# Transformer block: patch embedding, grouped-query attention and ternary gated feed-forward

A Trainium2 kernel in raw Bass, and a series of changes to it. Each change is traced through the code, then its result is given.

The kernel embeds 512 patch tokens in four tiles of 128 rows, adds one shared class row, and runs normalisation, rotary grouped-query attention, an output projection and a ternary-weight gated feed-forward layer. Each engine has one straight instruction stream: the tensor engine fills eight PSUM banks, the vector and scalar engines empty them, the GpSimd engine handles powers, rotary sums, softmax shifts and rounding, and queues move the data. Tiles, projections and feed-forward steps are unrolled as calls such as mix(t), rotate(s) and gate_up(k). Buffers such as rc, rs, pT, oT and xqT have two slots chosen by index parity, and banks are reused between stages. Beyond each stream's own order, all ordering comes from counting semaphores, each raised by an instruction and awaited with wait_ge, including waits between instructions of one engine.

## The inputs

The reference program's inputs, by name, type and shape:

~~~text
x: float32 [32, 3, 64, 64]
cls_tok: float32 [1, 1, 256]
L0_tok_W: float32 [256, 768]
L0_tok_b: float32 [256]
L0_tok_pos_emb: float32 [16, 256]
L0_attn_Wq: float32 [256, 1024]
L0_attn_Wk: float32 [256, 256]
L0_attn_Wv: float32 [256, 256]
L0_attn_Wo: float32 [1024, 256]
L0_ffn_w_gate: float32 [1024, 256]
L0_ffn_w_up: float32 [1024, 256]
L0_ffn_w_down: float32 [256, 1024]
~~~

## The kernel

This version passes the check below. Parts that the changes do not touch are left out, as marked.

~~~python
from contextlib import ExitStack
import concourse.bass as bass
from concourse import mybir
ALU = mybir.AluOpType
ACT = mybir.ActivationFunctionType
F32 = mybir.dt.float32
F32R = mybir.dt.float32r
BF16 = mybir.dt.bfloat16
AX_X = mybir.AxisListType.X
P = 128
B = 32
N = 16
S = N + 1
C = 256
CC = C // P
IN_FEAT = 768
FC = IN_FEAT // P
G, R, D = 4, 4, 64
HD = D // 2
INNER = 1024
IC = INNER // P
TOK = B * N
TILES = TOK // P
TI = P // N
PAIRS = TI // 2
HALF = TOK // 2
GK = G * S
EPS = 1e-5
MASKED = -1e30
MAGIC = 1.5 * 2.0 ** 23
QMAX = 127.0
SCALE = float(D) ** -0.5
XQ_BANK = (3, 0, 0, 0, 0)
DOWN_BANK = (7, 7, 1, 7, 1)
ORDER = (0, 1, 2, 3, 4)
BY_TILE = 3
WARM = 9
def build(nc, xT, w_tok, tok_b, pos, cls_tok, wq, wk, wv, wo, w_gate, w_up, w_down,
          cos_t, sin_t, mask_t, eye_f, out):
    with ExitStack() as ctx:
        def sb(name, shape, dt=F32):
            return ctx.enter_context(nc.sbuf_tensor(name, shape, dt))
        def sem(name):
            return ctx.enter_context(nc.semaphore(name))
        def share(*uses):
            sets, largest = [], 0
            for use in uses:
                with ExitStack() as until:
                    sets.append([until.enter_context(nc.sbuf_tensor(*t)) for t in use])
# ... lines 50 to 118 left out
        v_dram = nc.dram_tensor("v_scratch", [TOK + 1, C], F32, kind="Internal").ap()
        bank = [ctx.enter_context(nc.psum_tensor(f"bank{i}", [P, 512], F32)) for i in range(8)]
# ... lines 121 to 134 left out
        var_ready, rstd_ready, y_ready = sem("var_ready"), sem("rstd_ready"), sem("y_ready")
        yT_psum, yT_ready, yT_lo_ready = sem("yT_psum"), sem("yT_ready"), sem("yT_lo_ready")
        w_hi_ready, w_lo_ready = sem("w_hi_ready"), sem("w_lo_ready")
        v_psum, v_ready = sem("v_psum"), sem("v_ready")
        kc_psum, kc_copied = sem("kc_psum"), sem("kc_copied")
        vT_psum, vT_ready = sem("vT_psum"), sem("vT_ready")
        proj_psum, proj_read, roped = sem("proj_psum"), sem("proj_read"), sem("roped")
        kcls_placed, k_rotated, k_placed = sem("kcls_placed"), sem("k_rotated"), sem("k_placed")
        abs_done, tot_psum, wm_ready, tern_ready = (sem(n) for n in (
            "abs_done", "tot_psum", "wm_ready", "tern_ready"))
        wscale_ready, lifted, rounded = sem("wscale_ready"), sem("lifted"), sem("rounded")
        wo_summed = sem("wo_summed")
        s_psum, s_read, smax_ready, shifted, exp_done = (sem(n) for n in (
            "s_psum", "s_read", "smax_ready", "shifted", "exp_done"))
        srec_ready, probs_ready, pT_psum, pT_ready = (sem(n) for n in (
            "srec_ready", "probs_ready", "pT_psum", "pT_ready"))
        o_psum, oT_ready, a_psum, h1_ready = (sem(n) for n in (
            "o_psum", "oT_ready", "a_psum", "h1_ready"))
        var2_ready, rstd2_ready, xq_ready, xqT_psum, xqT_ready = (sem(n) for n in (
            "var2_ready", "rstd2_ready", "xq_ready", "xqT_psum", "xqT_ready"))
        gate_psum = sem("gate_psum")
        gu_psum, sg_ready, g2_ready, g2m_ready, g2q_ready, g2T_psum, g2T_ready = (sem(n) for n in (
            "gu_psum", "sg_ready", "g2_ready", "g2m_ready", "g2q_ready", "g2T_psum", "g2T_ready"))
        g2q_last, g2T_last = sem("g2q_last"), sem("g2T_last")
        scale1_ready, scale2_ready = sem("scale1_ready"), sem("scale2_ready")
        d_psum, out_ready = sem("d_psum"), sem("out_ready")
        block = ctx.enter_context(nc.Block())
        def rows(t):
            return 1 if t == 0 else P
        def tcols(t):
            return slice((t - 1) * P, t * P)
        def three(hi_lo, w_hi_lo):
            (hi, lo), (w_hi, w_lo) = hi_lo, w_hi_lo
            return (hi, w_hi), (hi, w_lo), (lo, w_hi)
        def combined(s):
            return s - s // (R + 1)
        ALL = range(TILES + 1)
        PATCH = range(1, TILES + 1)
        @block.sync
        def _(sp):
# ... lines 175 to 184 left out
            for c in range(2):
                sp.dma_start(wq_sb[:, :, 2 * c:2 * c + 2, :, :], wq[:, :, 2 * c:2 * c + 2, :, :])\
                    .then_inc(ld_wq[c], 16)
            sp.dma_start(wo_sb[:, :, :, :], wo).then_inc(ld_wo, 16)
            sp.dma_start(raw["gate"][:, :], w_gate).then_inc(ld_gate, 16)
            sp.dma_start(raw["up"][:, :], w_up).then_inc(ld_up, 16)
# ... lines 191 to 198 left out
            for g in range(G):
                sp.dma_start(vb[g * S:g * S + 1, :, g * D:(g + 1) * D],
                             v_dram[TOK:TOK + 1, g * D:(g + 1) * D].unsqueeze(1)
                             .broadcast_to([1, B, D])).then_inc(vb_loaded[0], 16)
            for half in range(2):
                bs = slice(half * B // 2, (half + 1) * B // 2)
# ... lines 205 to 217 left out
        def _(pe):
            def transpose_y(t):
                pe.wait_ge(y_ready, t + 1)
                if t == 2:
                    pe.wait_ge(yT_ready, 1)
                elif t >= 3:
                    pe.wait_ge(yT_lo_ready, t - 2)
                n = rows(t)
                for c in range(CC):
# ... lines 227 to 229 left out
            def values(t):
                if t >= 2:
                    pe.wait_ge(v_ready, t - 1)
                if t == 3:
                    pe.wait_ge(kc_copied, 1)
                if t == 0:
                    pe.wait_ge(yT_ready, 1)
                    for c in range(CC):
                        last = nc.tensor.matmul(bank[6][0:1, 0:C], yT_cls[:, c, :], wv_sb[:, c, :],
                                                start=c == 0, stop=c == CC - 1)
                    last.then_inc(v_psum, 1)
                    return
                pe.wait_ge(w_lo_ready, 1)
                pe.wait_ge(yT_ready, t + 1)
                for i, (y, w) in enumerate(three((yT_hi, yT_lo), (wv_hi, wv_lo))):
                    if i == 2:
                        pe.wait_ge(yT_lo_ready, t)
                    for c in range(CC):
                        last = nc.tensor.matmul(bank[6 + t % 2][:, 0:C], y[:, c, tcols(t)].bitcast(F32R),
                                                w[:, c, :].bitcast(F32R),
                                                start=i == 0 and c == 0, stop=i == 2 and c == CC - 1)
                last.then_inc(v_psum, 1)
            def project(s):
                half, r = divmod(s, R + 1)
                w_parts = (wk_hi, wk_lo) if r == 0 else \
                    (wq_hi[:, :, r - 1, :, :], wq_lo[:, :, r - 1, :, :])
                if s < 4:
                    pe.wait_ge(h_ready, s + 1)
                else:
                    pe.wait_ge(proj_read, s - 3)
                pe.wait_ge(w_lo_ready, r + 2)
                pe.wait_ge(yT_ready, 3 + 2 * half)
                for j in range(2):
                    for i, (y, w) in enumerate(three((yT_hi, yT_lo), w_parts)):
                        if i == 2:
                            pe.wait_ge(yT_lo_ready, 2 + 2 * half)
                        for c in range(CC):
                            last = nc.tensor.matmul(bank[s % 4][:, j * HALF:(j + 1) * HALF],
                                                    w[:, c, j, :].bitcast(F32R),
                                                    y[:, c, half * HALF:(half + 1) * HALF].bitcast(F32R),
                                                    start=i == 0 and c == 0, stop=i == 2 and c == CC - 1)
                last.then_inc(proj_psum, 1)
            def scores(t):
                half = (t - 1) // 2
                pe.wait_ge(k_placed, half + 1)
                pe.wait_ge(roped, R * (half + 1))
                if t == 1:
                    pe.wait_ge(kcls_placed, 1)
                if t <= 2:
                    pe.wait_ge(yT_lo_ready, 2 + t)
                else:
                    pe.wait_ge(s_read, t - 2)
                for b in range(TI):
                    img, row = (t - 1) * TI + b, b % 2 * D
                    for j in range(2):
                        last = nc.tensor.matmul(
                            bank[4 + t % 2][row:row + D, b // 2 * GK:(b // 2 + 1) * GK],
                            qr[:, j, img, :, :].rearrange("p r n -> p (r n)"), kb[:, j, img, :],
                            start=j == 0, stop=j == 1)
                last.then_inc(s_psum, 1)
            def transpose_probs(t, free):
                pe.wait_ge(*free)
                pe.wait_ge(probs_ready, t)
                for pr in range(PAIRS):
                    last = nc.tensor.transpose(bank[6][0:GK, pr * P:(pr + 1) * P],
                                               ex[:, t - 1, pr * GK:(pr + 1) * GK], eyef[:, :])
                last.then_inc(pT_psum, 1)
            def mix(t, pairs=(0, 1), xq_before=0):
                if xq_before:
                    pe.wait_ge(xqT_ready, xq_before)
                pe.wait_ge(pT_ready, t)
                if t == 1:
                    pe.wait_ge(vb_loaded[0], 16 * G)
                if t % 2:
                    pe.wait_ge(vb_loaded[1 + t // 2], 16 * G)
                for gp in pairs:
                    if t == 1:
                        pe.wait_ge(proj_read, 9 + gp)
                    else:
                        pe.wait_ge(oT_ready, 2 * t - 3 + gp)
                    for b in range(TI):
                        last = nc.tensor.matmul(
                            bank[gp][:, b * D:(b + 1) * D],
                            vb[:, (t - 1) * TI + b, gp * P:(gp + 1) * P],
                            pT[:, t % 2, b * D:(b + 1) * D], start=True, stop=True)
                    last.then_inc(o_psum, 1)
            def attend_out(t, free):
                pe.wait_ge(*free)
                if t == 0:
                    pe.wait_ge(wo_summed, R - 1)
                    pe.wait_ge(vT_ready, 1)
                    for gp in range(2):
                        last = nc.tensor.matmul(bank[7][0:1, 0:C], vT[:, gp:gp + 1], wo_sum[:, gp, :],
                                                start=gp == 0, stop=gp == 1)
                else:
                    for k in range(2 * R):
                        if k % R == 0:
                            pe.wait_ge(oT_ready, 2 * t - 1 + k // R)
                        last = nc.tensor.matmul(bank[7][:, 0:C], oT[:, t % 2, k // R, k % R, :],
                                                wo_sb[:, k // R, k % R, :],
                                                start=k == 0, stop=k == 2 * R - 1)
                last.then_inc(a_psum, 1)
            def transpose_xq(k, free):
                pe.wait_ge(*free)
                pe.wait_ge(xq_ready, k + 1)
                n = rows(ORDER[k])
                for c in range(CC):
                    last = nc.tensor.transpose(bankb[XQ_BANK[k]][:, c * P:c * P + n],
                                               xq[0:n, k % 2, c * P:(c + 1) * P], eyeb[0:n, 0:n])
                last.then_inc(xqT_psum, 1)
            def gate_up(k):
                n = rows(ORDER[k])
                pe.wait_ge(xqT_ready, k + 1)
                if k == 0:
                    pe.wait_ge(proj_read, 8)
                    pe.wait_ge(tern_ready, 4)
                for half in range(2):
                    if k:
                        pe.wait_ge(g2_ready, 2 * k + half - 1)
                    elif half:
                        pe.wait_ge(s_read, TILES)
                    for i, name in enumerate(("gate", "up")):
                        for c in range(CC):
                            col = c * INNER + half * 512
                            last = nc.tensor.matmul(bank[2 + 2 * half + i][0:n, :],
                                                    xqT[:, k % 2, c, 0:n],
                                                    tern[name][:, col:col + 512],
                                                    start=c == 0, stop=c == CC - 1)
                        last.then_inc(gu_psum if i else gate_psum, 1)
            def transpose_g2(k, free):
                pe.wait_ge(*free)
                n = rows(ORDER[k])
                for half in range(2):
                    pe.wait_ge(g2q_ready, 2 * k + half + 1)
                    for c in range(half * IC // 2, (half + 1) * IC // 2):
                        last = nc.tensor.transpose(bankb[6][:, c * P:c * P + n],
                                                   g2q[0:n, k % 2, c * P:(c + 1) * P], eyeb[0:n, 0:n])
                    last.then_inc(g2T_psum, 1)
# ... lines 368 to 377 left out
            def down(k, free):
                pe.wait_ge(*free)
                n = rows(ORDER[k])
                if k == 0:
                    pe.wait_ge(tern_ready, 6)
                for c in range(IC):
                    if c == IC // 2 and k == TILES:
                        pe.wait_ge(g2T_last, 1)
                    elif c % (IC // 2) == 0:
                        pe.wait_ge(g2T_ready, 2 * k + 1 + c // (IC // 2))
                    last = nc.tensor.matmul(bank[DOWN_BANK[k]][0:n, 0:C], g2T[:, k % 2, c, 0:n],
                                            tern["down"][:, c * C:(c + 1) * C],
                                            start=c == 0, stop=c == IC - 1)
                last.then_inc(d_psum, 1)
# ... lines 392 to 431 left out
            pe.wait_ge(v_ready, 4)
            for gp in range(2):
                last = nc.tensor.transpose(bank[7][:, gp:gp + 1], v_sb[0:1, 0, gp * P:(gp + 1) * P],
                                           eyef[0:1, 0:1])
            last.then_inc(vT_psum, 1)
# ... lines 437 to 443 left out
                .then_inc(tot_psum, 1)
            project(7)
            scores(2)
            project(8)
            transpose_probs(1, (v_ready, TILES + 1))
            project(9)
            mix(1, pairs=(0,))
            attend_out(0, (wm_ready, 1))
            mix(1, pairs=(1,))
            scores(3)
            transpose_probs(2, (pT_ready, 1))
            scores(4)
            pe.wait_ge(ld_wo, 16)
            pe.wait_ge(const_ready, 4)
            attend_out(1, (h1_ready, 1))
            transpose_xq(0, (proj_read, 9))
            mix(2, pairs=(0,))
            gate_up(0)
            mix(2, pairs=(1,))
            transpose_probs(3, (pT_ready, 2))
            transpose_xq(1, (oT_ready, 3))
            attend_out(2, (h1_ready, 2))
            mix(3, pairs=(0,), xq_before=2)
            gate_up(1)
            mix(3, pairs=(1,))
            transpose_xq(2, (oT_ready, 5))
            attend_out(3, (h1_ready, 3))
            transpose_g2(0, (pT_ready, 3))
            gate_up(2)
            transpose_probs(4, (g2T_ready, 2))
            down(0, (h1_ready, 4))
            mix(4, pairs=(0,), xq_before=3)
            transpose_g2(1, (pT_ready, 4))
            mix(4, pairs=(1,))
            transpose_xq(3, (oT_ready, 7))
            down(1, (out_ready, 1))
            gate_up(3)
            transpose_g2(2, (g2T_ready, 4))
            attend_out(4, (out_ready, 2))
            down(2, (oT_ready, 8))
            transpose_g2(3, (g2T_ready, 6))
# ... lines 485 to 490 left out
        def _(dve):
            links = [0]
            def link(ins):
                links[0] += 1
                ins.then_inc(dve_link, 1)
                dve.wait_ge(dve_link, links[0])
            def variance(t):
                n = rows(t)
                st = stats[0:n, t, 0, :]
                if t:
                    dve.wait_ge(embedded, t)
                    nc.vector.tensor_tensor(h_sb[:, t, :], bank[t - 1][:, 0:C], posb[:, :], ALU.add)\
                        .then_inc(h_ready, 1)
                    dve.wait_ge(h_ready, t)
                link(nc.vector.bn_stats(st[:, 0:6], h_sb[0:n, t, :]))
                link(nc.vector.bn_aggr(st[:, 6:8], st[:, 0:6]))
                nc.vector.tensor_scalar(rstd[0:n, t, 0, 0:1], st[:, 7:8], EPS, None, ALU.add)\
                    .then_inc(var_ready, 1)
            def norm1(t):
                n = rows(t)
                dve.wait_ge(rstd_ready, t + 1)
                if t >= 2:
                    dve.wait_ge(yT_psum, t - 1)
                nc.vector.tensor_scalar(y_sb[0:n, t % 2, :], h_sb[0:n, t, :], stats[0:n, t, 0, 6:7],
                                        rstd[0:n, t, 0, 1:2], ALU.subtract, ALU.mult)\
                    .then_inc(y_ready, 1)
            def copy_yT_lo(t):
                dve.wait_ge(yT_ready, t + 1)
                nc.vector.tensor_tensor(yT_lo[:, :, tcols(t)].bitcast(F32R),
                                        bank[4 + t % 2][:, 0:C].rearrange("p (c n) -> p c n", c=CC),
                                        yT_hi[:, :, tcols(t)], ALU.subtract).then_inc(yT_lo_ready, 1)
            def rotate(s):
                dve.wait_ge(proj_psum, s + 1)
                if s >= 2 and combined(s - 2):
                    dve.wait_ge(roped, combined(s - 2))
                if s >= 2 and (s - 2) % (R + 1) == 0:
                    dve.wait_ge(k_rotated, (s - 2) // (R + 1) + 1)
                x = bank[s % 4][:, :].rearrange("p (a n) -> p a n", n=N)
                for dst, tab in ((rc, cos_sb), (rs, sin_sb)):
                    last = nc.vector.tensor_tensor(
                        dst[:, s % 2, :, :].rearrange("p j (b n) -> p (j b) n", n=N), x,
                        tab[:, :].unsqueeze(1).broadcast_to([P, 2 * HALF // N, N]), ALU.mult)
                last.then_inc(proj_read, 1)
                if s % (R + 1):
                    return
                half = s // (R + 1)
                dve.wait_ge(proj_read, s + 1)
                if half:
                    dve.wait_ge(k_placed, half)
                nc.vector.tensor_tensor(kr[:, 0, :], rc[:, s % 2, 0, :], rs[:, s % 2, 1, :],
                                        ALU.subtract)
                nc.vector.tensor_tensor(kr[:, 1, :], rs[:, s % 2, 0, :], rc[:, s % 2, 1, :],
                                        ALU.add).then_inc(k_rotated, 1)
            def sum_wo(r):
                if r == 1:
                    dve.wait_ge(ld_wo, 16)
                else:
                    dve.wait_ge(wo_summed, r - 1)
                nc.vector.tensor_tensor(wo_sum[:, :, :], wo_sb[:, :, 0, :] if r == 1 else wo_sum[:, :, :],
                                        wo_sb[:, :, r, :], ALU.add).then_inc(wo_summed, 1)
            def mask_scores(t):
                dve.wait_ge(s_psum, t)
                v = sc[:, t - 1, :].rearrange("p (a k) -> p a k", k=S)
                nc.vector.tensor_tensor(
                    v, bank[4 + t % 2][:, 0:PAIRS * GK].rearrange("p (a k) -> p a k", k=S),
                    mask_sb[:, :].unsqueeze(1).broadcast_to([P, PAIRS * G, S]), ALU.add)\
                    .then_inc(s_read, 1)
                dve.wait_ge(s_read, t)
                nc.vector.tensor_reduce(smax[:, t - 1, :], v, AX_X, ALU.max).then_inc(smax_ready, 1)
            def sum_exps(t):
                dve.wait_ge(exp_done, t)
                link(nc.vector.tensor_reduce(ssum[:, t - 1, :],
                                             ex[:, t - 1, :].rearrange("p (a k) -> p a k", k=S),
                                             AX_X, ALU.add))
                nc.vector.reciprocal(srec[:, t - 1, :], ssum[:, t - 1, :]).then_inc(srec_ready, 1)
            def norm2(k):
                t = ORDER[k]
                n = rows(t)
                st = stats[0:n, t, 1, :]
                z = q1[0:n, t, :]
                dve.wait_ge(a_psum, k + 1)
                nc.vector.tensor_tensor(h_sb[0:n, t, :], bank[7][0:n, 0:C], h_sb[0:n, t, :], ALU.add)\
                    .then_inc(h1_ready, 1)
                dve.wait_ge(h1_ready, k + 1)
                link(nc.vector.bn_stats(st[:, 0:6], h_sb[0:n, t, :]))
                link(nc.vector.bn_aggr(st[:, 6:8], st[:, 0:6]))
                nc.vector.tensor_scalar(rstd[0:n, t, 1, 0:1], st[:, 7:8], EPS, None, ALU.add)\
                    .then_inc(var2_ready, 1)
                link(nc.vector.tensor_scalar(dx[0:n, k % 2, :], h_sb[0:n, t, :], st[:, 6:7], None,
                                             ALU.subtract))
                link(nc.vector.tensor_reduce(z[:, 0:1], dx[0:n, k % 2, :], AX_X, ALU.max,
                                             apply_absolute_value=True))
                dve.wait_ge(rstd2_ready, k + 1)
                r = rstd[0:n, t, 1, 1:2]
                link(nc.vector.tensor_scalar(z[:, 1:2], z[:, 0:1], r, 1e-5, ALU.mult, ALU.max))
                link(nc.vector.reciprocal(z[:, 2:3], z[:, 1:2]))
                link(nc.vector.tensor_scalar(z[:, 3:4], z[:, 2:3], QMAX, r, ALU.mult, ALU.mult))
                link(nc.vector.tensor_scalar(xm[0:n, k % 2, :], dx[0:n, k % 2, :], z[:, 3:4], MAGIC,
                                             ALU.mult, ALU.add))
                if k >= 2:
                    dve.wait_ge(xqT_psum, k - 1)
                nc.vector.tensor_scalar(xq[0:n, k % 2, :], xm[0:n, k % 2, :], -MAGIC, None, ALU.add)\
                    .then_inc(xq_ready, 1)
                nc.vector.tensor_tensor(z[:, 4:6], z[:, 1:2].broadcast_to([n, 2]), wdq[0:n, 0:2], ALU.mult)\
                    .then_inc(scale1_ready, 1)
            def gate_product(k):
# ... lines 597 to 599 left out
                for half in range(2):
                    dve.wait_ge(gu_psum, 2 * k + half + 1)
                    dve.wait_ge(sg_ready, 2 * k + half + 1)
                    g = g2[0:n, k % 2, half * 512:(half + 1) * 512]
# ... lines 604 to 620 left out
            def quantise_last():
                h, z = slice(0, 512), q1[:, ORDER[TILES], :]
                dve.wait_ge(scale2_ready, TILES + 1)
                dve.wait_ge(g2q_ready, 2 * TILES - 1)
                link(nc.vector.tensor_scalar(g2m[:, h], g2[:, 0, h], z[:, 3:4], MAGIC, ALU.mult, ALU.add))
                dve.wait_ge(g2T_psum, 2 * TILES - 3)
                nc.vector.tensor_scalar(g2q[:, 0, h], g2m[:, h], -MAGIC, None, ALU.add)\
                    .then_inc(g2q_last, 1)
            def copy_last_g2T():
                dve.wait_ge(g2T_psum, 2 * TILES + 2)
                dve.wait_ge(d_psum, TILES - 1)
                nc.vector.tensor_copy(g2T[:, 0, IC // 2:, :],
                                      bankb[2][:, 0:512].rearrange("p (c n) -> p c n", c=IC // 2))\
                    .then_inc(g2T_last, 1)
            def finish(k):
                t = ORDER[k]
                n = rows(t)
                dve.wait_ge(d_psum, k + 1)
                nc.vector.scalar_tensor_tensor(out=o_sb[0:n, t, :], in0=bank[DOWN_BANK[k]][0:n, 0:C],
                                               scalar=q1[0:n, t, 7:8], in1=h_sb[0:n, t, :],
                                               op0=ALU.mult, op1=ALU.add).then_inc(out_ready, 1)
            def clip(i, half):
                v = tern[("gate", "up", "down")[i]][:, half * INNER:(half + 1) * INNER]
                dve.wait_ge(rounded, 2 * i + half + 1)
                nc.vector.tensor_scalar(v, v, 1.0, -1.0, ALU.min, ALU.max).then_inc(tern_ready, 1)
# ... lines 646 to 650 left out
            variance(0)
            norm1(0)
            nc.vector.memset(vb[:, 0:B // 2, :], 0.0).then_inc(vb_zero, 1)
            dve.wait_ge(ld_pos, 16)
            dve.wait_ge(ld_b, 16)
            link(nc.vector.tensor_tensor(posb[:, :], pos_sb[:, :], b_sb[:, :], ALU.add))
            variance(1)
            variance(2)
            norm1(1)
            variance(3)
            norm1(2)
            copy_yT_lo(1)
            variance(4)
            copy_yT_lo(2)
            norm1(3)
            norm1(4)
            dve.wait_ge(ld_tab, 48)
            rotate(0)
            copy_yT_lo(3)
            dve.wait_ge(kc_psum, 1)
            nc.vector.tensor_copy(kcls[:, :], bank[7][:, 0:2]).then_inc(kc_copied, 1)
            rotate(1)
            copy_yT_lo(4)
            sum_wo(1)
            rotate(2)
            sum_wo(2)
            rotate(3)
            dve.wait_ge(vT_psum, 1)
            nc.vector.tensor_copy(vT[:, :], bank[7][:, 0:2]).then_inc(vT_ready, 1)
            rotate(4)
            rotate(5)
            rotate(6)
            sum_wo(3)
            mask_scores(1)
            dve.wait_ge(tot_psum, 1)
            nc.vector.tensor_scalar(wm[:, :], bank[7][:, 0:3], 1.0 / (C * INNER), 1e-5,
                                    ALU.mult, ALU.max).then_inc(wm_ready, 1)
            dve.wait_ge(wm_ready, 1)
            nc.vector.reciprocal(wscale[:, :], wm[:, :]).then_inc(wscale_ready, 1)
            link(nc.vector.tensor_scalar(wdq[:, :], wm[:, :], 1.0 / QMAX, None, ALU.mult))
            rotate(7)
            sum_exps(1)
            mask_scores(2)
            rotate(8)
            rotate(9)
            sum_exps(2)
            clip(0, 0)
            clip(0, 1)
            norm2(0)
            mask_scores(3)
            clip(1, 0)
            sum_exps(3)
            mask_scores(4)
            clip(1, 1)
            sum_exps(4)
            norm2(1)
            gate_product(0)
            product_scale(0)
            norm2(2)
            clip(2, 0)
            clip(2, 1)
            gate_product(1)
            product_scale(1)
            norm2(3)
            finish(0)
            gate_product(2)
# ... lines 717 to 719 left out
            product_scale(3)
            norm2(4)
            finish(2)
            finish(3)
# ... lines 724 to 729 left out
        def _(act):
            def copy_yT(t):
                act.wait_ge(yT_psum, t + 1)
                v = bank[4 + t % 2][:, 0:C].rearrange("p (c n) -> p c n", c=CC)
                if t == 0:
                    nc.scalar.copy(yT_cls[:, :, :], v[:, :, 0:1]).then_inc(yT_ready, 1)
                else:
                    nc.scalar.copy(yT_hi[:, :, tcols(t)].bitcast(F32R), v).then_inc(yT_ready, 1)
            def split_hi(w, hi, loaded):
                act.wait_ge(loaded, 16)
                nc.scalar.copy(hi.bitcast(F32R), w).then_inc(w_hi_ready, 1)
            def copy_v(t):
                act.wait_ge(v_psum, t + 1)
                nc.scalar.copy(v_sb[0:rows(t), t, :], bank[6 + t % 2][0:rows(t), 0:C])\
                    .then_inc(v_ready, 1)
            def place_keys(half):
                act.wait_ge(kb_zero, 1)
                act.wait_ge(k_rotated, half + 1)
                bs = slice(half * B // 2, (half + 1) * B // 2)
                for j in range(2):
                    for g in range(G):
                        ps = slice(g * HD, (g + 1) * HD)
                        last = nc.scalar.copy(kb[ps, j, bs, g * S + 1:(g + 1) * S],
                                              kr[ps, j, :].rearrange("p (b n) -> p b n", n=N))
                last.then_inc(k_placed, 1)
            def lift_weights(i, half):
                v = raw[("gate", "up", "down")[i]][:, half * INNER:(half + 1) * INNER]
                nc.scalar.activation(v, v, ACT.Identity, scale=wscale[:, i:i + 1], bias=magic[:, 0:1])\
                    .then_inc(lifted, 1)
            def round_weights(i, half):
                name = ("gate", "up", "down")[i]
                cols = slice(half * INNER, (half + 1) * INNER)
                act.wait_ge(lifted, 2 * i + half + 1)
                nc.scalar.activation(tern[name][:, cols], raw[name][:, cols], ACT.Identity,
                                     bias=magic[:, 1:2]).then_inc(rounded, 1)
            def exps(t):
                act.wait_ge(shifted, t)
                nc.scalar.activation(ex[:, t - 1, :], sc[:, t - 1, :], ACT.Exp, scale=SCALE)\
                    .then_inc(exp_done, 1)
            def copy_pT(t):
                act.wait_ge(pT_psum, t)
                if t >= 3:
                    act.wait_ge(o_psum, t - 2)
                nc.scalar.copy(pT[:, t % 2, :], bank[6][0:GK, :]).then_inc(pT_ready, 1)
            def copy_oT(t, pairs=(0, 1)):
                if t >= 3:
                    act.wait_ge(a_psum, ORDER.index(t - 2) + 1)
                for gp in pairs:
                    act.wait_ge(o_psum, 2 * t - 1 + gp)
                    nc.scalar.copy(
                        oT[:, t % 2, gp, :, :].rearrange("p r (b n) -> p b r n", n=N),
                        bank[gp][:, :].rearrange("p (b r n) -> p b r n", r=R, n=N))\
                        .then_inc(oT_ready, 1)
            def copy_xqT(k):
                act.wait_ge(xqT_psum, k + 1)
                if k >= 2:
                    act.wait_ge(gu_psum, 2 * k - 2)
                n = rows(ORDER[k])
                v = bankb[XQ_BANK[k]][:, 0:C].rearrange("p (c n) -> p c n", c=CC)
                nc.scalar.copy(xqT[:, k % 2, :, 0:n], v[:, :, 0:n]).then_inc(xqT_ready, 1)
            def silu(k):
                t = ORDER[k]
                n = rows(t)
                act.wait_ge(scale1_ready, k + 1)
                for half in range(2):
                    act.wait_ge(gate_psum, 2 * k + half + 1)
                    if k >= 2:
                        act.wait_ge(g2_ready, 2 * k + half - 3)
                    nc.scalar.activation(sg[0:n, k % 2, half * 512:(half + 1) * 512],
                                         bank[2 + 2 * half][0:n, :], ACT.Silu,
                                         scale=q1[0:n, t, 4:5]).then_inc(sg_ready, 1)
            def lift_product(k, halves=(0, 1)):
                t = ORDER[k]
                n = rows(t)
                act.wait_ge(scale2_ready, k + 1)
                for half in halves:
                    cols = slice(half * 512, (half + 1) * 512)
                    if k:
                        act.wait_ge(g2q_ready, 2 * k + half - 1)
                    nc.scalar.activation(g2m[0:n, cols], g2[0:n, k % 2, cols], ACT.Identity,
                                         scale=q1[0:n, t, 3:4], bias=magic[0:n, 0:1])\
                        .then_inc(lifted, 1)
            def copy_g2T(k, halves=(0, 1)):
                act.wait_ge(g2T_psum, 2 * k + len(halves))
                if k >= 2:
                    act.wait_ge(d_psum, k - 1)
                n = rows(ORDER[k])
                v = bankb[6].rearrange("p (c n) -> p c n", c=IC)
                for half in halves:
                    cs = slice(half * IC // 2, (half + 1) * IC // 2)
                    nc.scalar.copy(g2T[:, k % 2, cs, 0:n], v[:, cs, 0:n]).then_inc(g2T_ready, 1)
            act.dma_start(wtok_sb[:, 0, :], w_tok[0]).then_inc(ld_x[0], 16)
            act.dma_start(eyef[:, :], eye_f).then_inc(ld_eyef, 16)
            act.dma_start(h_sb[0:1, 0, :], cls_tok).then_inc(ld_cls, 16)
            act.dma_start(b_sb[:, :], tok_b.broadcast_to([P, C])).then_inc(ld_b, 16)
            split_hi(wv_sb[:, :, :], wv_hi[:, :, :], ld_wv)
            copy_yT(0)
# ... lines 827 to 833 left out
            copy_v(2)
            copy_yT(3)
            copy_yT(4)
            place_keys(0)
            copy_v(3)
            copy_v(4)
            act.wait_ge(kc_copied, 1)
            for j in range(2):
                for g in range(G):
                    ps = slice(g * HD, (g + 1) * HD)
                    last = nc.scalar.copy(kb[ps, j, :, g * S], kcls[ps, j:j + 1].broadcast_to([HD, B]))
            last.then_inc(kcls_placed, 1)
            for i, (name, s) in enumerate((("gate", ld_gate), ("up", ld_up), ("down", ld_down))):
                act.wait_ge(s, 16)
                nc.scalar.activation(tern[name][:, :], raw[name][:, :], ACT.Abs,
                                     accum_out=asum[:, i:i + 1]).then_inc(abs_done, 1)
            place_keys(1)
            exps(1)
            act.wait_ge(const_ready, 4)
            act.wait_ge(wscale_ready, 1)
            act.wait_ge(abs_done, 3)
            lift_weights(0, 0)
            lift_weights(0, 1)
# ... lines 857 to 861 left out
            lift_weights(1, 1)
            copy_oT(1)
            round_weights(1, 0)
            exps(3)
            copy_pT(2)
            round_weights(1, 1)
            exps(4)
            copy_xqT(0)
            nc.scalar.activation(ahead[:, :], mask_sb[:, 0:1], ACT.Silu)
            copy_oT(2, pairs=(0,))
            lift_weights(2, 0)
            silu(0)
            copy_oT(2, pairs=(1,))
            copy_pT(3)
            copy_xqT(1)
            lift_weights(2, 1)
            round_weights(2, 0)
            copy_oT(3, pairs=(0,))
            silu(1)
            round_weights(2, 1)
            copy_oT(3, pairs=(1,))
            lift_product(0)
            copy_xqT(2)
            copy_g2T(0)
            lift_product(1)
            copy_pT(4)
            silu(2)
            copy_oT(4, pairs=(0,))
            copy_g2T(1)
            copy_oT(4, pairs=(1,))
            copy_xqT(3)
            lift_product(2)
            silu(3)
            copy_g2T(2)
            lift_product(3)
            copy_g2T(3)
# ... lines 898 to 902 left out
        def _(pool):
            def inv_std(t, i, ready, done, k):
                n = rows(t)
                pool.wait_ge(ready, k + 1)
                nc.gpsimd.tensor_tensor(rstd[0:n, t, i, 1:2], rstd[0:n, t, i, 0:1], mhalf[0:n, :],
                                        ALU.pow).then_inc(done, 1)
            def split_lo(i, w, hi, lo):
                pool.wait_ge(w_hi_ready, i + 1)
                nc.gpsimd.tensor_tensor(lo.bitcast(F32R), w, hi, ALU.subtract).then_inc(w_lo_ready, 1)
            def combine(s):
                half, r = divmod(s, R + 1)
                pool.wait_ge(proj_read, s + 1)
                a, b = rc[:, s % 2, :, :], rs[:, s % 2, :, :]
                bs = slice(half * B // 2, (half + 1) * B // 2)
                for j, left, right, op in ((0, a[:, 0, :], b[:, 1, :], ALU.subtract),
                                           (1, b[:, 0, :], a[:, 1, :], ALU.add)):
                    last = nc.gpsimd.tensor_tensor(
                        qr[:, j, bs, r - 1, :], left.rearrange("p (b n) -> p b n", n=N),
                        right.rearrange("p (b n) -> p b n", n=N), op)
                last.then_inc(roped, 1)
            def shift(t):
                pool.wait_ge(smax_ready, t)
                v = sc[:, t - 1, :].rearrange("p (a k) -> p a k", k=S)
                nc.gpsimd.tensor_tensor(v, v, smax[:, t - 1, :].unsqueeze(2)
                                        .broadcast_to([P, PAIRS * G, S]), ALU.subtract)\
                    .then_inc(shifted, 1)
            def normalise(t):
                pool.wait_ge(srec_ready, t)
                v = ex[:, t - 1, :].rearrange("p (a k) -> p a k", k=S)
                nc.gpsimd.tensor_tensor(v, v, srec[:, t - 1, :].unsqueeze(2)
                                        .broadcast_to([P, PAIRS * G, S]), ALU.mult)\
                    .then_inc(probs_ready, 1)
            def inv_std2(k):
                inv_std(ORDER[k], 1, var2_ready, rstd2_ready, k)
            def round_product(k, halves=(0, 1)):
                n = rows(ORDER[k])
                for half in halves:
                    cols = slice(half * 512, (half + 1) * 512)
                    if k >= 2:
                        pool.wait_ge(g2T_psum, 2 * k + half - 3)
                    pool.wait_ge(lifted, 6 + 2 * k + halves.index(half) + 1)
                    nc.gpsimd.tensor_scalar(g2q[0:n, k % 2, cols], g2m[0:n, cols], 1.0, -MAGIC,
                                            ALU.mult, ALU.add).then_inc(g2q_ready, 1)
            nc.gpsimd.memset(kb[:, :, :, :], 0.0).then_inc(kb_zero, 1)
            nc.gpsimd.memset(magic[:, 0:1], MAGIC).then_inc(const_ready, 1)
            nc.gpsimd.memset(magic[:, 1:2], -MAGIC).then_inc(const_ready, 1)
# ... lines 949 to 958 left out
            for s in (1, 2, 3, 4, 6):
                combine(s)
            shift(1)
            normalise(1)
            combine(7)
            shift(2)
            combine(8)
            combine(9)
            normalise(2)
            inv_std2(0)
            shift(3)
            normalise(3)
            shift(4)
            normalise(4)
            inv_std2(1)
            inv_std2(2)
            round_product(0)
# ... lines 976 to 981 left out
def shape_constants():
    import numpy as np
    inv = (1.0 / np.float32(10000.0) ** (np.arange(0, D, 2, dtype=np.float32) / np.float32(D)))
    ang = np.arange(1, S, dtype=np.float32)[None, :] * inv.astype(np.float32)[:, None]
    cos_t = np.tile(np.cos(ang).astype(np.float32), (G, 1))
    sin_t = np.tile(np.sin(ang).astype(np.float32), (G, 1))
    q = np.arange(P)[:, None] % N + 1
    mask_t = np.where(np.arange(S)[None, :] <= q, 0.0, MASKED).astype(np.float32)
    return {"cos_t": cos_t, "sin_t": sin_t, "mask_t": mask_t,
            "eye_f": np.eye(P, dtype=np.float32)}
def kernel(**inputs):
# ... lines 993 to 997 left out
    lay = {
# ... lines 999 to 1001 left out
        "pos": np.tile(a["L0_tok_pos_emb"], (TI, 1)),
# ... lines 1003 to 1015 left out
    for name, v in lay.items():
        v = np.ascontiguousarray(v)
        arrays[f"in_{name}"] = v
        args[name] = nc.dram_tensor(f"in_{name}", v.shape, mybir.dt.from_np(v.dtype),
                                    kind="ExternalInput").ap()
    out = nc.dram_tensor("out_0", (B, S, C), F32, kind="ExternalOutput").ap()
# ... lines 1022 to 1025 left out
~~~

## The check

Each version is built for the chip and then run in the instruction-level simulator with its race detector on. The run must end, and the outputs must be finite and agree with the reference within bounds. A version can fail by a data race (a PSUM bank conflict among them), a semaphore race, a deadlock, NaN or inf, wrong values, a read of memory that it has not written, or a refusal by the build. The simulator fills memory that was never written with NaN and refuses most reads of bytes that still belong to an earlier tile.

## Change 1, to the kernel above

~~~diff
--- before.py
+++ after.py
@@ -661,8 +661,8 @@
             norm1(2)
             copy_yT_lo(1)
             variance(4)
+            norm1(3)
             copy_yT_lo(2)
-            norm1(3)
             norm1(4)
             dve.wait_ge(ld_tab, 48)
             rotate(0)
@@ -671,16 +671,21 @@
             nc.vector.tensor_copy(kcls[:, :], bank[7][:, 0:2]).then_inc(kc_copied, 1)
             rotate(1)
             copy_yT_lo(4)
-            sum_wo(1)
+            dve.wait_ge(kc_copied, 1)
+            dve.wait_ge(kb_zero, 1)
+            for j in range(2):
+                for g in range(G):
+                    ps = slice(g * HD, (g + 1) * HD)
+                    last = nc.vector.tensor_copy(kb[ps, j, :, g * S],
+                                                 kcls[ps, j:j + 1].broadcast_to([HD, B]))
+            last.then_inc(kcls_placed, 1)
             rotate(2)
-            sum_wo(2)
             rotate(3)
             dve.wait_ge(vT_psum, 1)
             nc.vector.tensor_copy(vT[:, :], bank[7][:, 0:2]).then_inc(vT_ready, 1)
             rotate(4)
             rotate(5)
             rotate(6)
-            sum_wo(3)
             mask_scores(1)
             dve.wait_ge(tot_psum, 1)
             nc.vector.tensor_scalar(wm[:, :], bank[7][:, 0:3], 1.0 / (C * INNER), 1e-5,
~~~

The change moves norm1(3) ahead of copy_yT_lo(2), takes the three sum_wo calls out of the vector engine's stream, and adds copies of kcls into kb there. Two things are to be checked: whether the writes of kb's class columns are ordered among themselves and before scores reads them through kcls_placed, and whether wo_summed reaches the R - 1 that attend_out(0) waits for.

The added vector-engine loop writes `kb[ps, j, :, g * S]` in eight copies after `dve.wait_ge(kc_copied, 1)` and `dve.wait_ge(kb_zero, 1)`. The scalar engine keeps its own eight copies to the same columns, after `act.wait_ge(kc_copied, 1)`. That count is raised by the copy into kcls, issued before rotate(1). The scalar engine's closer tie is copy_v(4): v_psum 5 follows values(4), which waits for yT_lo_ready 4 from copy_yT_lo(4). The added copies stand directly behind copy_yT_lo(4), so nothing orders the two sets of writes. scores(1) needs kcls_placed at 1, which either set supplies. Both sets write equal values, so a chip's kb bytes would not be harmed; the check's ordering rule is broken.

attend_out(0) waits for wo_summed at R - 1 = 3, one count per sum_wo call, and the diff removes all three calls. This second fault would park the tensor engine. It stands behind mix(1, pairs=(0,)), which needs probabilities from exps(1), and exps(1) follows the scalar engine's kb copies. The race on kb is therefore met first.

Verdict: it fails with a data race.

Result: the version failed with a data race.

~~~text
RaceCondition: Single-core race (core 0)
WRITE(kb) without proper synchronization with prior op WRITE(kb) which is DVE instruction #41, but this WRITE is only synchronized with DVE instructions through #40.
Prior Instruction I-911 : DVE TensorCopy wait:S[kb_zero]>=1 out=[dt.float32@kb_set:[[4352, 32], [68, 32]]] in=[dt.float32@kcls_set:[[2, 32], [0, 32]]] 
Current Instruction I-1282 : ACT TensorCopy wait:S[kc_copied]>=1 out=[dt.float32@kb_set:[[4352, 32], [68, 32]]] in=[dt.float32@kcls_set:[[2, 32], [0, 32]]] 
~~~

## Change 2, to the kernel above

~~~diff
--- before.py
+++ after.py
@@ -457,15 +457,13 @@
             pe.wait_ge(const_ready, 4)
             attend_out(1, (h1_ready, 1))
             transpose_xq(0, (proj_read, 9))
-            mix(2, pairs=(0,))
+            mix(2)
             gate_up(0)
-            mix(2, pairs=(1,))
             transpose_probs(3, (pT_ready, 2))
             transpose_xq(1, (oT_ready, 3))
             attend_out(2, (h1_ready, 2))
-            mix(3, pairs=(0,), xq_before=2)
             gate_up(1)
-            mix(3, pairs=(1,))
+            mix(3, xq_before=2)
             transpose_xq(2, (oT_ready, 5))
             attend_out(3, (h1_ready, 3))
             transpose_g2(0, (pT_ready, 3))
~~~

The change issues both pairs of mix(2) before gate_up(0) and both pairs of mix(3) after gate_up(1). Two things are to be checked: whether the waits of gate_up(1) and mix(3) can be met in the order in which the scalar engine runs copy_oT and silu, and whether copy_xqT(1) has read bank 0 before mix(3) writes it.

gate_up(1) waits for xqT_ready 2 and g2_ready 1 and 2. gate_product(0) waits for gu_psum and sg_ready at 1 and 2, from gate_up(0) and silu(0). On the scalar engine silu(0) and copy_xqT(1) stand ahead of `copy_oT(3, pairs=(0,))`. silu(0) follows `copy_oT(2, pairs=(0,))`, whose o_psum 3 comes from mix(2), now wholly ahead of gate_up(0). mix(2) itself needs oT_ready 1 and 2, from copy_oT(1). So gate_up(1) needs nothing from mix(3).

mix(3) waits for pT_ready 3 and oT_ready 3 and 4, given by copy_pT(3) and the two halves of copy_oT(2), all ahead of copy_oT(3). That copy then receives o_psum 5, and silu(1) behind it finds gate_psum 3 and 4 already raised by gate_up(1). No wait turns back on itself.

`XQ_BANK[1]` is 0. transpose_xq(1) writes bank 0 after oT_ready 3, copy_xqT(1) reads it and raises xqT_ready to 2, and `mix(3, xq_before=2)` waits for that count before its first matmul. The bank is read before it is rewritten.

Verdict: it passes the check.

Result: the version passed the check.

## Change 3, on top of change 2

~~~diff
--- before.py
+++ after.py
@@ -240,10 +240,8 @@
                     last.then_inc(v_psum, 1)
                     return
                 pe.wait_ge(w_lo_ready, 1)
-                pe.wait_ge(yT_ready, t + 1)
+                pe.wait_ge(yT_lo_ready, t)
                 for i, (y, w) in enumerate(three((yT_hi, yT_lo), (wv_hi, wv_lo))):
-                    if i == 2:
-                        pe.wait_ge(yT_lo_ready, t)
                     for c in range(CC):
                         last = nc.tensor.matmul(bank[6 + t % 2][:, 0:C], y[:, c, tcols(t)].bitcast(F32R),
                                                 w[:, c, :].bitcast(F32R),
@@ -258,11 +256,9 @@
                 else:
                     pe.wait_ge(proj_read, s - 3)
                 pe.wait_ge(w_lo_ready, r + 2)
-                pe.wait_ge(yT_ready, 3 + 2 * half)
+                pe.wait_ge(yT_lo_ready, 2 + 2 * half)
                 for j in range(2):
                     for i, (y, w) in enumerate(three((yT_hi, yT_lo), w_parts)):
-                        if i == 2:
-                            pe.wait_ge(yT_lo_ready, 2 + 2 * half)
                         for c in range(CC):
                             last = nc.tensor.matmul(bank[s % 4][:, j * HALF:(j + 1) * HALF],
                                                     w[:, c, j, :].bitcast(F32R),
@@ -294,7 +290,7 @@
                     last = nc.tensor.transpose(bank[6][0:GK, pr * P:(pr + 1) * P],
                                                ex[:, t - 1, pr * GK:(pr + 1) * GK], eyef[:, :])
                 last.then_inc(pT_psum, 1)
-            def mix(t, pairs=(0, 1), xq_before=0):
+            def mix(t, xq_before=0):
                 if xq_before:
                     pe.wait_ge(xqT_ready, xq_before)
                 pe.wait_ge(pT_ready, t)
@@ -302,7 +298,9 @@
                     pe.wait_ge(vb_loaded[0], 16 * G)
                 if t % 2:
                     pe.wait_ge(vb_loaded[1 + t // 2], 16 * G)
-                for gp in pairs:
+                for gp in range(2):
+                    if t == 1 and gp:
+                        attend_out(0, (wm_ready, 1))
                     if t == 1:
                         pe.wait_ge(proj_read, 9 + gp)
                     else:
@@ -447,9 +445,7 @@
             project(8)
             transpose_probs(1, (v_ready, TILES + 1))
             project(9)
-            mix(1, pairs=(0,))
-            attend_out(0, (wm_ready, 1))
-            mix(1, pairs=(1,))
+            mix(1)
             scores(3)
             transpose_probs(2, (pT_ready, 1))
             scores(4)
@@ -470,9 +466,8 @@
             gate_up(2)
             transpose_probs(4, (g2T_ready, 2))
             down(0, (h1_ready, 4))
-            mix(4, pairs=(0,), xq_before=3)
             transpose_g2(1, (pT_ready, 4))
-            mix(4, pairs=(1,))
+            mix(4, xq_before=3)
             transpose_xq(3, (oT_ready, 7))
             down(1, (out_ready, 1))
             gate_up(3)
@@ -672,13 +667,21 @@
             sum_wo(1)
             rotate(2)
             sum_wo(2)
+            sum_wo(3)
             rotate(3)
+            dve.wait_ge(kc_copied, 1)
+            dve.wait_ge(kb_zero, 1)
+            for j in range(2):
+                for g in range(G):
+                    ps = slice(g * HD, (g + 1) * HD)
+                    last = nc.vector.tensor_copy(kb[ps, j, :, g * S],
+                                                 kcls[ps, j:j + 1].broadcast_to([HD, B]))
+            last.then_inc(kcls_placed, 1)
             dve.wait_ge(vT_psum, 1)
             nc.vector.tensor_copy(vT[:, :], bank[7][:, 0:2]).then_inc(vT_ready, 1)
             rotate(4)
             rotate(5)
             rotate(6)
-            sum_wo(3)
             mask_scores(1)
             dve.wait_ge(tot_psum, 1)
             nc.vector.tensor_scalar(wm[:, :], bank[7][:, 0:3], 1.0 / (C * INNER), 1e-5,
@@ -769,10 +772,10 @@
                 if t >= 3:
                     act.wait_ge(o_psum, t - 2)
                 nc.scalar.copy(pT[:, t % 2, :], bank[6][0:GK, :]).then_inc(pT_ready, 1)
-            def copy_oT(t, pairs=(0, 1)):
+            def copy_oT(t):
                 if t >= 3:
                     act.wait_ge(a_psum, ORDER.index(t - 2) + 1)
-                for gp in pairs:
+                for gp in range(2):
                     act.wait_ge(o_psum, 2 * t - 1 + gp)
                     nc.scalar.copy(
                         oT[:, t % 2, gp, :, :].rearrange("p r (b n) -> p b r n", n=N),
@@ -835,12 +838,6 @@
             place_keys(0)
             copy_v(3)
             copy_v(4)
-            act.wait_ge(kc_copied, 1)
-            for j in range(2):
-                for g in range(G):
-                    ps = slice(g * HD, (g + 1) * HD)
-                    last = nc.scalar.copy(kb[ps, j, :, g * S], kcls[ps, j:j + 1].broadcast_to([HD, B]))
-            last.then_inc(kcls_placed, 1)
             for i, (name, s) in enumerate((("gate", ld_gate), ("up", ld_up), ("down", ld_down))):
                 act.wait_ge(s, 16)
                 nc.scalar.activation(tern[name][:, :], raw[name][:, :], ACT.Abs,
@@ -866,27 +863,24 @@
             exps(4)
             copy_xqT(0)
             nc.scalar.activation(ahead[:, :], mask_sb[:, 0:1], ACT.Silu)
-            copy_oT(2, pairs=(0,))
+            copy_oT(2)
             lift_weights(2, 0)
             silu(0)
-            copy_oT(2, pairs=(1,))
             copy_pT(3)
             copy_xqT(1)
             lift_weights(2, 1)
             round_weights(2, 0)
-            copy_oT(3, pairs=(0,))
             silu(1)
             round_weights(2, 1)
-            copy_oT(3, pairs=(1,))
+            copy_oT(3)
             lift_product(0)
             copy_xqT(2)
             copy_g2T(0)
             lift_product(1)
             copy_pT(4)
             silu(2)
-            copy_oT(4, pairs=(0,))
             copy_g2T(1)
-            copy_oT(4, pairs=(1,))
+            copy_oT(4)
             copy_xqT(3)
             lift_product(2)
             silu(3)
~~~

The change makes project and the patch-tile calls of values wait on yT_lo_ready in place of yT_ready, runs mix and copy_oT unsplit, and moves the kcls copies into kb to the vector engine. Two things are to be checked: whether yT_lo_ready at the awaited counts also covers the yT_hi columns read, and whether the new order of mix, transpose_g2, copy_oT and silu leaves no cycle of waits.

copy_yT_lo(t) begins with `dve.wait_ge(yT_ready, t + 1)`, reads yT_hi at tcols(t), and raises yT_lo_ready to t. values(t) waiting for yT_lo_ready t therefore also stands behind the yT_hi copy of its columns. project waits for 2 or 4; copy_yT_lo(2) and copy_yT_lo(4) had waited for yT_ready 3 and 5, which cover columns 0:256 and 256:512. The wait only moves to the front of the same call, ahead of matmuls that raise no semaphore, so it adds no circle.

silu(1) needs gate_psum 3 and 4 from gate_up(1), which precedes mix(3); copy_oT(3) behind silu(1) then takes o_psum 5 and 6. silu(0) follows copy_oT(2), whose o_psum 3 and 4 come from mix(2), ahead of gate_up(0).

transpose_g2(1) needs pT_ready 4 and g2q_ready 3 and 4, fed by copy_pT(4) and lift_product(1). mix(4) needs xqT_ready 3, pT_ready 4 and oT_ready 5 and 6, all from scalar work ahead of copy_g2T(1). copy_g2T(1) takes g2T_psum 4 and copy_oT(4) takes o_psum 7 and 8, in the order the tensor engine issues them. The moved kcls copies wait for kc_copied 1 and kb_zero 1 and raise the kcls_placed 1 that scores(1) awaits; they stand ahead of rotate(4), which scores(1) needs anyway through roped 4. Every wait looks back.

Verdict: it passes the check.

Result: the version passed the check.

## Change 4, on top of change 3

~~~diff
--- before.py
+++ after.py
@@ -299,8 +299,6 @@
                 if t % 2:
                     pe.wait_ge(vb_loaded[1 + t // 2], 16 * G)
                 for gp in range(2):
-                    if t == 1 and gp:
-                        attend_out(0, (wm_ready, 1))
                     if t == 1:
                         pe.wait_ge(proj_read, 9 + gp)
                     else:
@@ -314,7 +312,7 @@
             def attend_out(t, free):
                 pe.wait_ge(*free)
                 if t == 0:
-                    pe.wait_ge(wo_summed, R - 1)
+                    pe.wait_ge(wo_summed, 1)
                     pe.wait_ge(vT_ready, 1)
                     for gp in range(2):
                         last = nc.tensor.matmul(bank[7][0:1, 0:C], vT[:, gp:gp + 1], wo_sum[:, gp, :],
@@ -353,7 +351,7 @@
                                                     xqT[:, k % 2, c, 0:n],
                                                     tern[name][:, col:col + 512],
                                                     start=c == 0, stop=c == CC - 1)
-                        last.then_inc(gu_psum if i else gate_psum, 1)
+                    last.then_inc(gu_psum, 1)
             def transpose_g2(k, free):
                 pe.wait_ge(*free)
                 n = rows(ORDER[k])
@@ -448,6 +446,7 @@
             mix(1)
             scores(3)
             transpose_probs(2, (pT_ready, 1))
+            attend_out(0, (wm_ready, 1))
             scores(4)
             pe.wait_ge(ld_wo, 16)
             pe.wait_ge(const_ready, 4)
@@ -516,8 +515,6 @@
                 dve.wait_ge(proj_psum, s + 1)
                 if s >= 2 and combined(s - 2):
                     dve.wait_ge(roped, combined(s - 2))
-                if s >= 2 and (s - 2) % (R + 1) == 0:
-                    dve.wait_ge(k_rotated, (s - 2) // (R + 1) + 1)
                 x = bank[s % 4][:, :].rearrange("p (a n) -> p a n", n=N)
                 for dst, tab in ((rc, cos_sb), (rs, sin_sb)):
                     last = nc.vector.tensor_tensor(
@@ -534,13 +531,6 @@
                                         ALU.subtract)
                 nc.vector.tensor_tensor(kr[:, 1, :], rs[:, s % 2, 0, :], rc[:, s % 2, 1, :],
                                         ALU.add).then_inc(k_rotated, 1)
-            def sum_wo(r):
-                if r == 1:
-                    dve.wait_ge(ld_wo, 16)
-                else:
-                    dve.wait_ge(wo_summed, r - 1)
-                nc.vector.tensor_tensor(wo_sum[:, :, :], wo_sb[:, :, 0, :] if r == 1 else wo_sum[:, :, :],
-                                        wo_sb[:, :, r, :], ALU.add).then_inc(wo_summed, 1)
             def mask_scores(t):
                 dve.wait_ge(s_psum, t)
                 v = sc[:, t - 1, :].rearrange("p (a k) -> p a k", k=S)
@@ -654,8 +644,8 @@
             norm1(2)
             copy_yT_lo(1)
             variance(4)
+            norm1(3)
             copy_yT_lo(2)
-            norm1(3)
             norm1(4)
             dve.wait_ge(ld_tab, 48)
             rotate(0)
@@ -664,11 +654,6 @@
             nc.vector.tensor_copy(kcls[:, :], bank[7][:, 0:2]).then_inc(kc_copied, 1)
             rotate(1)
             copy_yT_lo(4)
-            sum_wo(1)
-            rotate(2)
-            sum_wo(2)
-            sum_wo(3)
-            rotate(3)
             dve.wait_ge(kc_copied, 1)
             dve.wait_ge(kb_zero, 1)
             for j in range(2):
@@ -677,6 +662,8 @@
                     last = nc.vector.tensor_copy(kb[ps, j, :, g * S],
                                                  kcls[ps, j:j + 1].broadcast_to([HD, B]))
             last.then_inc(kcls_placed, 1)
+            rotate(2)
+            rotate(3)
             dve.wait_ge(vT_psum, 1)
             nc.vector.tensor_copy(vT[:, :], bank[7][:, 0:2]).then_inc(vT_ready, 1)
             rotate(4)
@@ -693,13 +680,18 @@
             sum_exps(1)
             mask_scores(2)
             rotate(8)
+            clip(0, 0)
             rotate(9)
             sum_exps(2)
-            clip(0, 0)
             clip(0, 1)
-            norm2(0)
+            dve.wait_ge(ld_wo, 16)
+            link(nc.vector.tensor_tensor(wo_sum[:, :, :], wo_sb[:, :, 0, :], wo_sb[:, :, 1, :], ALU.add))
+            link(nc.vector.tensor_tensor(wo_sum[:, :, :], wo_sum[:, :, :], wo_sb[:, :, 2, :], ALU.add))
+            nc.vector.tensor_tensor(wo_sum[:, :, :], wo_sum[:, :, :], wo_sb[:, :, 3, :], ALU.add)\
+                .then_inc(wo_summed, 1)
             mask_scores(3)
             clip(1, 0)
+            norm2(0)
             sum_exps(3)
             mask_scores(4)
             clip(1, 1)
@@ -793,7 +785,7 @@
                 n = rows(t)
                 act.wait_ge(scale1_ready, k + 1)
                 for half in range(2):
-                    act.wait_ge(gate_psum, 2 * k + half + 1)
+                    act.wait_ge(gu_psum, 2 * k + half + 1)
                     if k >= 2:
                         act.wait_ge(g2_ready, 2 * k + half - 3)
                     nc.scalar.activation(sg[0:n, k % 2, half * 512:(half + 1) * 512],
@@ -957,8 +949,8 @@
             combine(8)
             combine(9)
             normalise(2)
+            shift(3)
             inv_std2(0)
-            shift(3)
             normalise(3)
             shift(4)
             normalise(4)
~~~

The change removes rotate's k_rotated wait, signals gu_psum once per half, and reorders attend_out(0), the wo_sum additions, norm1(3), the kcls copies, clip(0, 0), norm2(0) and shift(3). Two things are to be checked: whether the moved instructions' waits can all be met without a cycle between engines, and whether rc and rs are rewritten only after the kr instructions have read them.

attend_out(0) waits for wm_ready 1, wo_summed 1 and vT_ready 1. The wo_sum additions follow sum_exps(2) and clip(0, 1) and, besides their own links, need only ld_wo. scores(3) precedes attend_out(0), so mask_scores(3) gets s_psum 3 and feeds shift(3); inv_std2(0) comes next on GpSimd, and norm2(0) stands behind mask_scores(3) with a_psum 1 available. clip(0, 0) asks for rounded 1; round_weights(0, 0) itself waits for lifted 1, not for rotate(9). norm1(3) asks for yT_psum 2, less than the 3 that copy_yT(2) needs before copy_yT_lo(2). The kcls copies need kc_copied and the GpSimd memset's kb_zero. silu asks for gu_psum 2k + half + 1, and each half raises it once.

rotate(2) rewrites slot 0 after the kcls copies, which wait for kc_copied 1. That count is raised by a vector copy issued behind rotate(0)'s kr pair, and the Trainium skill's PSUM page calls the VectorE queue strict FIFO, so the reads are done. rotate(7) rewrites slot 1 behind mask_scores(1), whose `dve.wait_ge(s_read, t)` awaits a vector addition issued after rotate(5)'s kr pair.

Verdict: it passes the check.

Result: the version passed the check.

## Change 5, on top of change 3

~~~diff
--- before.py
+++ after.py
@@ -240,8 +240,10 @@
                     last.then_inc(v_psum, 1)
                     return
                 pe.wait_ge(w_lo_ready, 1)
-                pe.wait_ge(yT_lo_ready, t)
+                pe.wait_ge(yT_ready, t + 1)
                 for i, (y, w) in enumerate(three((yT_hi, yT_lo), (wv_hi, wv_lo))):
+                    if i == 2:
+                        pe.wait_ge(yT_lo_ready, t)
                     for c in range(CC):
                         last = nc.tensor.matmul(bank[6 + t % 2][:, 0:C], y[:, c, tcols(t)].bitcast(F32R),
                                                 w[:, c, :].bitcast(F32R),
@@ -256,9 +258,11 @@
                 else:
                     pe.wait_ge(proj_read, s - 3)
                 pe.wait_ge(w_lo_ready, r + 2)
-                pe.wait_ge(yT_lo_ready, 2 + 2 * half)
+                pe.wait_ge(yT_ready, 3 + 2 * half)
                 for j in range(2):
                     for i, (y, w) in enumerate(three((yT_hi, yT_lo), w_parts)):
+                        if i == 2:
+                            pe.wait_ge(yT_lo_ready, 2 + 2 * half)
                         for c in range(CC):
                             last = nc.tensor.matmul(bank[s % 4][:, j * HALF:(j + 1) * HALF],
                                                     w[:, c, j, :].bitcast(F32R),
@@ -353,7 +357,7 @@
                                                     xqT[:, k % 2, c, 0:n],
                                                     tern[name][:, col:col + 512],
                                                     start=c == 0, stop=c == CC - 1)
-                        last.then_inc(gu_psum if i else gate_psum, 1)
+                    last.then_inc(gu_psum, 1)
             def transpose_g2(k, free):
                 pe.wait_ge(*free)
                 n = rows(ORDER[k])
@@ -448,6 +452,7 @@
             mix(1)
             scores(3)
             transpose_probs(2, (pT_ready, 1))
+            attend_out(0, (wm_ready, 1))
             scores(4)
             pe.wait_ge(ld_wo, 16)
             pe.wait_ge(const_ready, 4)
~~~

The change restores separate yT_ready waits in values and project, increments only gu_psum in gate_up, and adds an attend_out(0) call after transpose_probs(2). Two things are to be checked: whether the a_psum counts awaited by norm2 and copy_oT match the attend_out calls they stand for, and whether gate_psum reaches the counts that silu waits for.

mix(1) already calls `attend_out(0, (wm_ready, 1))` between its pairs, raising a_psum to 1. norm2(0) waits for a_psum 1 and then reads `bank[7][0:n, 0:C]`. The added call writes `bank[7][0:1, 0:C]` again; its waits, wm_ready 1, wo_summed 3 and vT_ready 1, were met by the first call. The tensor engine's latest tie to the vector engine there is transpose_probs(2): probs_ready 2 follows normalise(2) and sum_exps(2). Then come clip(0, 0), clip(0, 1) and norm2(0)'s read, so nothing orders that read against the second write, in the same bank and quadrant. The Trainium skill's PSUM page says the hardware does not arbitrate such a pair, so a chip can suffer too if the two meet. The extra count also lifts a_psum to 2, which norm2(1) and copy_oT(3) take as attend_out(1).

silu(0) waits for gate_psum 1, but gate_up's rewritten line raises only gu_psum, so the diff takes away that count. This second fault parks the scalar engine at silu(0). gate_up(0) stands after the added call on the tensor engine, so the bank 7 conflict is met first.

Verdict: it fails with a data race.

Result: the version failed with a data race.

~~~text
PsumBankConflict: PSUM bank conflict (core 0): PE WRITE(bank7) and the earlier DVE READ(bank7) both use PSUM bank 7, partitions 0-31, and nothing orders them: the earlier instruction is DVE instruction #84 and engine PE is only synchronized with DVE instructions through #81. Two engines may not access one 2048-byte PSUM bank within the same 32-partition quadrant at the same time, reads included and whether or not their bytes overlap (here partitions 0-0 on DVE and 0-0 on PE): the bank is one single-ported RAM per partition and the hardware does not arbitrate. On trn2 the NEFF runs to completion and NRT reports TRAINIUM_NC_ERROR_TYPE_PSUM_COLLISION (NRT_EXEC_COMPLETED_WITH_ERR, code 1004), a colliding read can return corrupted data and a colliding Activation or DVE write is mostly dropped; measured for every pairing of a PE write, an Activation read or write and a DVE read or write in one block, clean across quadrants and across banks. Order the two with a semaphore wait, or put them on different banks. (neuron-cc's scheduler fences such pairs, in a pass concourse does not run; Tile serializes the accesses to each PSUM bank.)
[cut]
~~~
